# A change to a kernel

A Trainium2 kernel in raw Bass. Each change is traced through the code before it is run; then its result is given, and at the end why.

## The inputs

From the reference program:

~~~python
kernel_name = 'mk_cond_resid_d4_seqx_r4_e3e60c'
~~~

The reference program's inputs, by name, type and shape:

~~~text
x: float32 [8, 256, 1024]
itok_B_0_4: int32 [8]
condB_codebook: float32 [8]
itok_B_0_2: int32 [8]
itok_B_0_7: int32 [8]
L0_cond_weight: float32 [1024, 1024]
L0_cond_lora_A: float32 [5, 1024, 32]
L0_cond_lora_B_w: float32 [1024, 32]
L1_cond_weight: float32 [1024, 1024]
L1_cond_scale_log: float32 [1024, 8, 1]
L1_cond_lora_A: float32 [64, 1024]
L1_cond_lora_B: float32 [1024, 64]
L2_cond_W: float32 [1024, 1024]
L2_cond_lora_A: float32 [5, 1024, 32]
L2_cond_lora_B_w: float32 [1024, 32]
L3_cond_W: float32 [1024, 1024]
L3_cond_Wr: float32 [8, 1024]
L3_cond_A: float32 [8, 16, 1024]
L3_cond_B: float32 [8, 1024, 16]
~~~

## The kernel

This version passes the check below. Parts that the changes do not touch are left out, as marked.

~~~python
from contextlib import ExitStack
from math import factorial
import concourse.bass as bass
from concourse import mybir
ALU = mybir.AluOpType
ACT = mybir.ActivationFunctionType
AX = mybir.AxisListType
F32 = mybir.dt.float32
F32R = mybir.dt.float32r
I32 = mybir.dt.int32
U32 = mybir.dt.uint32
P = 128
LOG2E = 1.4426950408889634
LN2_HIGH = 0.693359375
LN2_LOW = -2.12194440054690583e-4
ROUND = 1.5 * (1 << 23)
EXP_TERMS = 8
EXP_LOW, EXP_HIGH = -87.0, 88.0
BANK = 512
class Chain:
    def __init__(self, eng, sem):
        self.eng, self.sem, self.n = eng, sem, 0
    def __call__(self, instruction):
        instruction.then_inc(self.sem, 1)
        self.n = self.n + 1
        self.eng.wait_ge(self.sem, self.n)
def build(nc, x, lab0, codebook, lab2, lab7, W0, A0, B0, W1, scale_log, A1, B1, W2, A2, B2, W3, Wr, A3, B3, out):
    BATCH, SEQ, D = x.shape
    LABELS, _, R = A0.shape
    R1 = A1.shape[0]
    E, RE, _ = A3.shape
    ER = E * RE
    KT = D // P
    G1 = scale_log.shape[1]
    LEVELS = codebook.shape[0]
    TILES = BATCH * SEQ // P
    PER_BATCH = SEQ // P
    C_H, C_LOGIT, C_LOW2 = D, D + ER, D + ER + E
    C_ALL = C_LOW2 + LABELS * R
    NR = ER + E
    assert (D, PER_BATCH, D // G1, ER, KT, LEVELS, R1, R) == (1024, 2, P, P, 8, 8, 64, 32)
    C_A = D + R
    PASSES = 3 * KT + 2
    B2_PASS, U_PASS = KT - 1, 3 * KT + 1
    HALF = KT // 2
    OFF = 2 * R
    SEL = (0, OFF + C_LOW2)
    W_TILE = C_LOW2 + 2 * R
    PART = W_TILE // 3
    Q = 32
    QUARTERS = P // Q
    SEL_PITCH = OFF + C_LOW2 + 2 * R
    def thirds(width):
        part = -(-width // 6) * 2
        return [(n * part, min(width, (n + 1) * part)) for n in range(3)]
    def pass_of(t):
        return t if t < B2_PASS else t + 1
    def splits(t):
        return t + 1 if t <= 2 * KT else t + 2
    with ExitStack() as ctx:
        def sb(name, shape, dt=F32):
            return ctx.enter_context(nc.sbuf_tensor(name, shape, dt))
        def sem(name):
            return ctx.enter_context(nc.semaphore(name))
        ident = sb("ident", [P, P])
        bp = sb("bp", [2 * R, C_ALL])
        bs = sb("bs", [P, KT, 2 * R], F32R)
        scale, rscale = sb("scale", [P, KT, G1]), sb("rscale", [P, KT, G1])
        exp_t, exp_n = sb("exp_t", [P, 2, KT, G1]), sb("exp_n", [P, KT, G1], I32)
        book = sb("book", [P, LEVELS])
        steps = sb("steps", [P, LEVELS])
        thr = sb("thr", [P, LEVELS])
        tmp8 = sb("tmp8", [P, 2 * LEVELS])
        labi = sb("labi", [1, 2 * BATCH], I32)
        labf = sb("labf", [1, 4 * BATCH])
        labu = sb("labu", [1, 2 * BATCH], I32)
        lab7i = sb("lab7i", [P, BATCH], I32)
        lab7f = sb("lab7f", [P, BATCH])
        iota_i = sb("iota_i", [P, E], I32)
        iota_f = sb("iota_f", [P, E])
        bias7 = sb("bias7", [P, BATCH, E])
        def place(name, at, shape, dt=F32):
            with ExitStack() as spot:
                if at:
                    spot.enter_context(nc.sbuf_tensor(f"{name}_at", [P, at // 4], F32))
                return spot.enter_context(nc.sbuf_tensor(name, shape, dt))
        T_LO = 42240
        hg_hi, hg_lo = place("hg_hi", 0, [P, KT, C_LOW2], F32R), place("hg_lo", T_LO, [P, KT, C_LOW2], F32R)
        w0_raw = place("w0_raw", T_LO, [P, KT, C_LOW2])
        hc_hi, hc_lo = place("hc_hi", 0, [P, KT, C_ALL], F32R), place("hc_lo", T_LO, [P, KT, C_ALL], F32R)
        h_hi, h_lo = place("h_hi", 0, [P, KT, SEL_PITCH], F32R), place("h_lo", T_LO, [P, KT, SEL_PITCH], F32R)
        q = place("q", 37120, [P, KT, P])
        ldelta = [place("ldelta0", T_LO + 37120, [P, D]), place("ldelta1", 196608, [P, D])]
        g = place("g", 84480, [P, KT, C_LOW2])
        cres = place("cres", 84480, [P, KT, C_ALL])
        a_hi, a_lo = place("a_hi", 121600, [P, D], F32R), place("a_lo", 125696, [P, D], F32R)
        bst = place("bst", 129792, [P, D], F32R)
        qtmp = place("qtmp", 133888, [P, KT, P])
        w_hi, w_lo = place("w_hi", 137984, [P, 2, KT, P], F32R), place("w_lo", 146176, [P, 2, KT, P], F32R)
        w_st = place("w_st", 154368, [P, 2, KT, P])
        a2_raw = place("a2_raw", 154368, [P, KT, LABELS * R])
        a_t = place("a_t", 162816, [P, KT, C_A])
        a0_raw = place("a0_raw", 154368, [P, KT, LABELS * R])
        low_hi = place("low_hi", 154368, [P, KT, LABELS * R], F32R)
        tsel_h, tsel_l = place("tsel_h", 159488, [P, 2, P], F32R), place("tsel_l", 160512, [P, 2, P], F32R)
        a0_hi = place("a0_hi", 126720, [P, KT, LABELS * R], F32R)
        a0_lo = place("a0_lo", 131840, [P, KT, LABELS * R], F32R)
        low_lo = place("low_lo", 162816, [P, KT, LABELS * R], F32R)
        x_st = place("x_st", 167936, [P, 2, D])
        xt = place("xt", 176128, [P, KT, P])[:]
        xt_hi, xt_lo = place("xt_hi", 180224, [P, 2, KT, P], F32R), place("xt_lo", 188416, [P, 2, KT, P], F32R)
        b3_raw = place("b3_raw", 196608, [P, KT, E, RE])
        b3_hi, b3_lo = place("b3_hi", 137984, [P, D], F32R), place("b3_lo", 146176, [P, D], F32R)
        vb_hi, vb_lo = place("vb_hi", 92672, [P, C_LOW2], F32R), place("vb_lo", 97312, [P, C_LOW2], F32R)
# ... lines 115 to 121 left out
        top_i = place("top_i", 114880, [P, 8], U32)
        def row(n, rows=slice(0, P), width=D):
            return a_t[rows, n, 0:width]
        a3_st, wr_st, b1_st, b2_st, a1_st = row(6), row(7, slice(0, E)), row(5), row(4, width=KT * R), row(3)
        b1_dup = b1_st.rearrange("p (k u r) -> p k u r", k=KT, u=2)
        b2_raw = b2_st.rearrange("p (k r) -> p k r", k=KT)
        acc = ctx.enter_context(nc.psum_tensor("acc", [P, 2, 3 * BANK], F32))
        aux = ctx.enter_context(nc.psum_tensor("aux", [P, 2 * BANK], F32))
        def in_banks(slot, h, c0, c1):
            lead = (OFF, 0)[h]
            for bank in range(3):
                a, b = max(c0, bank * PART - lead), min(c1, (bank + 1) * PART - lead)
                if a < b:
                    at = bank * BANK + a + lead - bank * PART
                    yield acc[:, slot, at:at + b - a], a, b
        def in_bank(slot, h, c0, c1):
            (where, _, _), = in_banks(slot, h, c0, c1)
            return where
        def v_columns(slot):
            return acc[:, slot, 0:2 * R] if slot == 0 else in_bank(slot, 1, C_LOW2, W_TILE)
        w3_in = [sem(f"w3_in{k}") for k in range(KT)]
        small_in, tables_in, a3_in, a2_in = sem("small_in"), sem("tables_in"), sem("a3_in"), sem("a2_in")
# ... lines 144 to 163 left out
        w_split = sem("w_split")
# ... lines 165 to 170 left out
        ld_ready = sem("ld_ready")
        ld_eye = sem("ld_eye")
        v_ready = sem("v_ready")
        n_ready = sem("n_ready")
        w1e_done = sem("w1e_done")
# ... lines 176 to 197 left out
        GLINKS = 10
        WARM, BRIDGE = 14, 16
        SELS = 4
        x_rows = x.rearrange("b s d -> (b s) d")
        out_rows = out.rearrange("b s d -> (b s) d")
        def slices(w):
            return w.rearrange("(k p) i -> p k i", p=P)
        WRITTEN = (tuple(range(KT)), tuple(range(KT)), tuple(reversed(range(KT))), tuple(range(KT)))
        def table_count(stage, k):
            return KT * stage + WRITTEN[stage].index(k) + 1
        def read_order(p):
            if p == 2 * KT:
                return tuple(reversed(range(KT)))
            if p == 2 * KT + 1:
                return tuple(reversed(range(KT - 1))) + (KT - 1,)
            return tuple(range(KT))
        def wait_used(eng, p, k):
            at = read_order(p).index(k)
            if at < KT - 1:
                eng.wait_ge(h_used, (KT - 1) * p + at + 1)
            else:
                eng.wait_ge(acc_done, p + 1)
        def a_block(m, ks=slice(0, KT)):
            return a_t[:, ks, 0:D].rearrange("p k (a f) -> p k a f", a=QUARTERS)[:, :, :, bass.ds(m * Q, Q)]
        def quartered(w):
            return w.rearrange("p k (a q) -> p k a q", a=QUARTERS)
        def tile_schedule(eng, tile):
            tile(0, 0, 0, False, True)
            tile(1, 0, 1, True, True)
            with eng.Fori(1, BATCH - 1) as b:
                for h in range(2):
                    tile(b * 2 + h, b, h, True, True)
            tile(TILES - 2, BATCH - 1, 0, True, True)
            tile(TILES - 1, BATCH - 1, 1, True, False)
            tile(TILES, BATCH, 0, True, None)
        a3_tiles = [(k, min(KT, k + 3)) for k in range(0, KT, 3)]
        def w3_at(k):
            return acc[:, 1, 0:D] if k % 2 else aux[:, :]
        def a3_at(bank, k0, k1):
            return acc[:, min(bank, 1), 2 * BANK:2 * BANK + (k1 - k0) * NR].rearrange("p (k c) -> p k c", k=k1 - k0)
        block = ctx.enter_context(nc.Block())
        @block.sync
        def _(sp):
            for h in range(2):
                sp.sem_inc(out_done[h], 32)
            def load_w2(t):
                if t >= 2:
                    sp.wait_ge(w_split, splits(t - 2))
                sp.dma_start(w_st[:, t % 2], slices(W2)[:, :, t * P:(t + 1) * P]).then_inc(w_in[t % 2], 16)
            def load_w1(n):
                sp.dma_start(row(n), W1[n * P:(n + 1) * P, :]).then_inc(w1_in[n], 16)
            for k in range(KT):
                sp.dma_start(g[:, :, k * P:(k + 1) * P], slices(W3)[:, :, k * P:(k + 1) * P]).then_inc(w3_in[k], 16)
# ... lines 251 to 257 left out
            for u in range(2):
                sp.dma_start(b1_dup[:, :, u], B1.rearrange("(k p) r -> p k r", p=P)).then_inc(lora_in, 16)
                sp.dma_start(row(3, slice(u * R1, (u + 1) * R1)), A1).then_inc(lora_in, 16)
            load_w1(0)
            load_w1(1)
# ... lines 263 to 281 left out
            load_w1(7)
            sp.wait_ge(w_split, splits(KT - 1))
            for l in range(LABELS):
                sp.dma_start(a2_raw[:, :, l * R:(l + 1) * R], A2[l].rearrange("(k p) r -> p k r", p=P)).then_inc(a2_in, 16)
            for k in range(KT):
                wait_used(sp, KT, k)
                sp.dma_start(w0_raw[:, k, 0:D], W0[k * P:(k + 1) * P, :]).then_inc(w0_in[k], 16)
                sp.dma_start(w0_raw[:, k, D:C_A], B0[k * P:(k + 1) * P, :]).then_inc(w0_in[k], 16)
            sp.wait_ge(w1e_done, KT)
            for e in range(E):
                sp.dma_start(b3_raw[:, :, e], B3[e].rearrange("(k p) r -> p k r", p=P)).then_inc(b3_in, 16)
            sp.wait_ge(a2_done, KT)
            for l in range(LABELS):
                for a in range(QUARTERS):
                    sp.dma_start(a0_raw[a * Q:(a + 1) * Q, :, l * R:(l + 1) * R],
                                 A0[l].rearrange("(a k q) r -> a q k r", a=QUARTERS, q=Q)[a]).then_inc(a0_in, 16)
            sp.wait_ge(w_split, splits(3 * KT - 1))
            sp.wait_ge(u_done, 1)
            def load_x(h, row):
                for a in range(QUARTERS):
                    f0 = a * (D // QUARTERS)
                    sp.dma_start(x_st[a * Q:(a + 1) * Q, h].rearrange("r (c f) -> r c f", c=QUARTERS),
                                 x_rows[bass.ds(row, P), f0:f0 + D // QUARTERS].rearrange("(c r) f -> r c f", r=Q)
                                 ).then_inc(x_in[h], 16)
            for t in range(2):
                load_x(t, t * P)
            BANK_2 = [list(in_banks(h, h, 0, D))[2][1] for h in range(2)]
            def tile_io(t, h, load, store):
                if load:
                    sp.wait_ge(x_tr, t * 2 + 2)
                    load_x(h, t * P + 2 * P)
                if store:
                    for bank in range(2):
                        sp.wait_ge(o_act[bank], t + 1)
                    c = BANK_2[h]
                    sp.dma_start(out_rows[bass.ds(t * P, P), 0:c], out_sb[:, h, 0:c]).then_inc(out_done[h], 16)
                    sp.wait_ge(o_dve, t + 1)
                    sp.dma_start(out_rows[bass.ds(t * P, P), c:D], out_sb[:, h, c:D]).then_inc(out_done[h], 16)
# ... lines 320 to 326 left out
            for t in range(TILES - 4, TILES):
                tile_io(t, t % 2, False, True)
            for h in range(2):
                sp.wait_ge(out_done[h], 32 * (TILES // 2 + 1))
        @block.gpsimd
        def _(pool):
            def add_eye(tile, m):
                return pool.tensor_tensor(tile[:, m, :], tile[:, m, :], ident[:], ALU.add)
            pool.memset(ident[:], 0.0).then_inc(made, 1)
            pool.wait_ge(made, 1)
            pool.affine_select(out=ident[:], in_=ident[:], compare_op=ALU.not_equal, fill=1.0, base=0,
                               pattern=[[-1, P]], channel_multiplier=1).then_inc(made, 1)
            pool.iota(iota_i[:], pattern=[[1, E]], base=0, channel_multiplier=0).then_inc(made, 1)
            pool.wait_ge(made, 3)
            pool.memset(a_lo[R1:2 * R1].bitcast(F32), 0.0).then_inc(a1_zero, 1)
            pool.wait_ge(a1_zero, 1)
            def eye_w2(t):
                pool.wait_ge(w_in[t % 2], 16 * (t // 2 + 1))
                add_eye(w_st[:, t % 2], t).then_inc(w_eye, 1)
            def eye_delta(n):
                pool.wait_ge(v_ready, n + 1)
                at = ldelta[n % 2][:, n * P:(n + 1) * P]
                pool.tensor_tensor(at, at, ident[:], ALU.add).then_inc(ld_eye, 1)
            def eye_w0(k):
                pool.wait_ge(w0_in[k], 32)
                at = w0_raw[:, k, k * P:(k + 1) * P]
                pool.tensor_tensor(at, at, ident[:], ALU.add).then_inc(w0_eye, 1)
            for k in range(KT):
                pool.wait_ge(w3_in[k], 16)
                add_eye(g[:, :, k * P:(k + 1) * P], k).then_inc(w3_eye, 1)
                if k == 0:
                    eye_w2(0)
            eye_w2(1)
            for n in range(4):
                eye_w2(n + 2)
                eye_delta(n)
            eye_w2(6)
            eye_w2(7)
            eye_delta(4)
            for k in range(KT):
                eye_w0(k)
            for n in (5, 6, 7):
                eye_delta(n)
            def label(which, b):
                return pool.value_load(labu[0:1, bass.ds(b + which * BATCH, 1)], min_val=0, max_val=LABELS - 1)
            def select(h, c, label_, parts):
                for dst, src in zip((h_hi, h_lo), parts):
                    pool.tensor_copy(dst[:, :, SEL[h] + c:SEL[h] + c + R],
                                     src[:, :, bass.ds(label_ * R, R)]).then_inc(sel_ready, 1)
            def select_both(h, l0, l2):
                select(h, 0, l0, (a0_hi, a0_lo))
                select(h, R, l2, (low_hi, low_lo))
            def twice(ap, rows):
                return ap.unsqueeze(1).to_broadcast([rows, 2, ap.shape[-1]])
            def mixer(l2, h):
                for ts, c, rows in ((tsel_h, c_hi, P), (tsel_l, c_lo, 2 * R)):
                    pool.tensor_copy(ts[0:rows, h].rearrange("p (u c) -> p u c", u=2)[:, :, R:2 * R],
                                     twice(c[0:rows, bass.ds(l2 * R, R)], rows)).then_inc(tsel_ready, 1)
            pool.wait_ge(w_split, splits(KT - 1))
            for n, ts in enumerate((tsel_h, tsel_l)):
                pool.memset(ts[:].bitcast(F32), 0.0).then_inc(zeroed, 1)
            pool.wait_ge(zeroed, 2)
            for n, (h, rows) in enumerate(((0, slice(0, 2 * R)), (1, slice(0, 2 * R)), (0, slice(2 * R, P)),
                                           (1, slice(2 * R, P)))):
                pool.tensor_copy(tsel_h[rows, h].rearrange("p (u c) -> p u c", u=2),
                                 twice(ident[rows, rows], 2 * R)).then_inc(eyed, 1)
                pool.wait_ge(eyed, n + 1)
            pool.wait_ge(tables, 2)
            first_l0, first_l2 = label(0, 0), label(1, 0)
            pool.wait_ge(a0_done, 1)
            pool.wait_ge(acc_done, PASSES)
            select(0, 0, first_l0, (a0_hi, a0_lo))
            pool.wait_ge(low_done, 1)
            select(0, R, first_l2, (low_hi, low_lo))
            pool.wait_ge(h_ready, 4 * KT)
            select_both(1, first_l0, first_l2)
            pool.wait_ge(vb_done, 5)
            for h in range(2):
                mixer(first_l2, h)
            with pool.Fori(1, BATCH) as b:
# ... lines 407 to 415 left out
        def _(act):
            act.sem_inc(acc_free, 2)
            def w_high(t, src, dst=None):
                dst = w_hi[:, t % 2] if dst is None else dst
                act.copy(dst, src).then_inc(w_hi_done, 1)
            def w2_high(t):
                act.wait_ge(w_eye, t + 1)
                w_high(t, w_st[:, t % 2])
            for k in range(KT):
                act.wait_ge(w3_t, k + 1)
                act.copy(hg_hi[:, k, 0:D], w3_at(k)).then_inc(split_hi, 1)
                if k == 0:
                    w2_high(0)
                if k in (0, 1):
                    act.wait_ge(a3_t, k + 1)
                    for bank in ((0, 1), (2,))[k]:
                        k0, k1 = a3_tiles[bank]
                        act.copy(hg_hi[:, k0:k1, C_H:C_LOW2], a3_at(bank, k0, k1)).then_inc(a3_hd, 1)
            w2_high(1)
            act.wait_ge(lora_in, 64)
            act.copy(a_hi[:], a1_st).then_inc(a1_hd, 1)
            act.wait_ge(b1_t, 1)
            act.mul(bst[:], aux[:, :], 0.5).then_inc(b1_hd, 1)
            act.wait_ge(small_in, 64)
            act.mul(bs[:, :, 0:R], b2_raw, 0.5).then_inc(b2_hd, 1)
            def copy_delta(n):
                act.wait_ge(ld_done, n + 1)
                if n >= 2:
                    act.wait_ge(w1e_done, n - 1)
                act.copy(ldelta[n % 2][:], aux[:, :]).then_inc(ld_ready, 1)
            def normalise(n):
                act.wait_ge(v_ready, n + 1)
                act.wait_ge(tables, 1)
                for gr in range(G1):
                    at = a_t[:, n, gr * P:(gr + 1) * P]
                    act.activation(at, at, ACT.Copy, scale=rscale[:, n, gr:gr + 1]).then_inc(n_ready, 1)
            def evacuate(dst, slot, row0, rows, width):
                parts = thirds(width)
                part = parts[0][1]
                banks = acc[row0:row0 + rows, slot, :].rearrange("p (n c) -> p n c", n=3)
                even = 3 if width == 3 * part else 2
                last = act.copy(dst[:, 0:even * part].rearrange("p (n c) -> p n c", n=even), banks[:, 0:even, 0:part])
                if even == 2:
                    last.then_inc(acc_part, 1)
                    last = act.copy(dst[:, 2 * part:width], banks[:, 2, 0:width - 2 * part])
                last.then_inc(acc_free, 1)
            def w2_step(t):
                act.wait_ge(acc_done, pass_of(t - 2) + 1)
                w2_high(t)
            def w1_high(n):
                act.wait_ge(w1_t, n + 1)
                act.wait_ge(acc_done, pass_of(KT + n - 2) + 1)
                w_high(n, aux[:, :].rearrange("p (k o) -> p k o", k=KT))
            def out_g(m):
                p = pass_of(m)
                act.wait_ge(acc_done, p + 1)
                evacuate(g[:, m, :], p % 2, 0, P, C_LOW2)
            def out_a(n):
                p = pass_of(KT + n)
                act.wait_ge(acc_done, p + 1)
                evacuate(a_t[:, n, :], p % 2, 0, P, C_A)
            def w0_high(k):
                act.wait_ge(w0_eye, k + 1)
                wait_used(act, KT, k)
                act.copy(hg_hi[:, k, 0:C_A], w0_raw[:, k, 0:C_A]).then_inc(split_hi, 1)
            copy_delta(0)
            w2_step(2)
            out_g(0)
            normalise(0)
            copy_delta(1)
            w2_step(3)
            out_g(1)
            normalise(1)
            copy_delta(2)
            w2_step(4)
            out_g(2)
            w2_step(5)
            out_g(3)
            normalise(2)
            copy_delta(3)
            w2_step(6)
            out_g(4)
            normalise(3)
            copy_delta(4)
            w2_step(7)
            out_g(5)
            out_g(6)
            normalise(4)
            copy_delta(5)
            act.wait_ge(acc_done, B2_PASS + 1)
            evacuate(bp[R:2 * R, :], B2_PASS % 2, 0, R, C_LOW2)
            w1_high(0)
            for k in range(6):
                w0_high(k)
            out_g(7)
            for k in range(6, KT):
                w0_high(k)
            w1_high(1)
            normalise(5)
            copy_delta(6)
            out_a(0)
            w1_high(2)
            out_a(1)
            w1_high(3)
            normalise(6)
            copy_delta(7)
            out_a(2)
            w1_high(4)
            out_a(3)
            normalise(7)
            w1_high(5)
            out_a(4)
            w1_high(6)
            out_a(5)
            w1_high(7)
            out_a(6)
            def a_high(t):
                act.wait_ge(acc_done, t)
                w_high(t, a_block(t - 2 * KT), quartered(w_hi[:, t % 2]))
            act.wait_ge(acc_done, 2 * KT)
            act.wait_ge(acc_free, 2 + 2 * KT)
            w_high(0, a_block(0, slice(0, KT - 1)), quartered(w_hi[:, 0, 0:KT - 1]))
            act.wait_ge(acc_part, KT + 1)
            act.wait_ge(a2_in, 16 * LABELS)
            act.wait_ge(w1e_done, KT)
            for k in WRITTEN[2]:
                wait_used(act, 2 * KT, k)
                act.copy(hc_hi[:, k, 0:C_LOW2], g[:, k, :]).then_inc(split_hi, 1)
                act.copy(hc_hi[:, k, C_LOW2:], a2_raw[:, k, :]).then_inc(a2_hd, 1)
            out_a(7)
            act.wait_ge(acc_free, 2 + 2 * KT + 1)
            w_high(0, a_block(0, slice(KT - 1, KT)), quartered(w_hi[:, 0, KT - 1:KT]))
            act.mul(bs[:, :, 0:R], a_t[:, :, D:C_A], 0.5).then_inc(u_hd, 1)
            a_high(2 * KT + 1)
            def out_c(m, slot):
                evacuate(cres[:, m, :], slot, 0, P, C_ALL)
            with act.Fori(0, KT // 2 - 1) as i:
                for h in range(2):
# ... lines 554 to 557 left out
            act.wait_ge(a0_in, 16 * LABELS * QUARTERS)
            act.copy(a0_hi[:], a0_raw[:]).then_inc(a0_hd, 1)
            act.wait_ge(acc_done, 3 * KT)
            out_c(6, 1)
            act.wait_ge(b3_t, 1)
            act.copy(b3_hi[:], aux[:, :]).then_inc(b3_hd, 1)
            def x_high(t, h, half):
                act.wait_ge(x_tr, t * 2 + (half + 1))
                ks = slice(half * HALF, (half + 1) * HALF)
                act.copy(xt_hi[:, h, ks, :], xt[:, ks, :]).then_inc(x_hd, 1)
            x_high(0, 0, 0)
            x_high(0, 0, 1)
            act.wait_ge(acc_done, 3 * KT + 1)
            out_c(7, 0)
            act.wait_ge(acc_free, 2 + 3 * KT + 1)
            act.copy(low_hi[:], cres[:, :, C_LOW2:]).then_inc(low_hd, 1)
            for k in WRITTEN[3]:
                wait_used(act, U_PASS, k)
                act.copy(h_hi[:, k, OFF:OFF + C_LOW2], cres[:, k, 0:C_LOW2]).then_inc(split_hi, 1)
            act.wait_ge(acc_done, PASSES)
            evacuate(bp[0:R, :], 1, R, R, C_ALL)
            def split_bp():
                act.wait_ge(bp_added, 2)
                act.wait_ge(h_ready, 4 * KT)
                for half in range(2):
                    act.copy(c_hi[half * 2 * R:half * 2 * R + R, :], bp[0:R, C_LOW2:C_ALL]).then_inc(vb_hd, 1)
                for half in range(2):
                    act.copy(vb_hi[half * 2 * R:(half + 1) * 2 * R, :], bp[:, 0:C_LOW2]).then_inc(vb_hd, 1)
            def tile(t, b, h, finish, ahead):
                if finish:
                    act.wait_ge(v_tr, t)
                    act.copy(vt[:], aux[:, BANK:BANK + P]).then_inc(v_hd, 1)
                if ahead:
                    if finish:
                        act.wait_ge(main_done, t)
                    x_high(t + 1, 1 - h, 0)
                if finish:
                    act.wait_ge(mix_done, t)
                    act.copy(vm[:], aux[:, BANK + P:BANK + 2 * P]).then_inc(m_hd, 1)
                    act.wait_ge(d_ready, t)
                    act.activation(gate[:, 24:25], gate[:, 25:26], ACT.Exp).then_inc(e_ready, 1)
# ... lines 599 to 602 left out
                if finish:
                    act.wait_ge(g_tr, t)
                    act.copy(hgt_h[:], aux[:, BANK + 2 * P:BANK + 3 * P]).then_inc(g_hd, 1)
                    act.wait_ge(out_done[1 - h], (b + h) * 32)
                    for bank, (where, c0, c1) in enumerate(list(in_banks(1 - h, 1 - h, 0, D))[:2]):
                        act.wait_ge(o_done, t * 3 + (bank - 2))
                        act.copy(out_sb[:, 1 - h, c0:c1], where).then_inc(o_act[bank], 1)
            tile_schedule(act, tile)
        @block.vector
        def _(dve):
            link = Chain(dve, dve_chain)
            def w_low(t, src, count, dst=None, high=None):
                dst, high = (w_lo[:, t % 2], w_hi[:, t % 2]) if dst is None else (dst, high)
                dve.wait_ge(w_hi_done, count)
                dve.tensor_tensor(dst, src, high.bitcast(F32), ALU.subtract).then_inc(w_split, 1)
            def w2_low(t):
                w_low(t, w_st[:, t % 2], t + 1)
# ... lines 620 to 643 left out
            link(dve.tensor_scalar(book[:], book[:], tmp8[:, 10:11], None, ALU.mult))
            link(dve.tensor_tensor(thr[:, 0:7], book[:, 0:7], book[:, 1:8], ALU.add))
            link(dve.tensor_scalar(thr[:, 0:7], thr[:, 0:7], 0.5, None, ALU.mult))
            link(dve.tensor_tensor(steps[:, 0:7], book[:, 1:8], book[:, 0:7], ALU.subtract))
            def th(j):
                return thr[:, j:j + 1]
            link(dve.tensor_tensor(th(1), th(1), th(3), ALU.min))
            link(dve.tensor_tensor(th(5), th(5), th(3), ALU.max))
            link(dve.tensor_tensor(th(0), th(0), th(1), ALU.min))
            link(dve.tensor_tensor(th(6), th(6), th(5), ALU.max))
            link(dve.tensor_scalar(th(2), th(2), th(1), th(3), ALU.max, ALU.min))
            link(dve.tensor_scalar(th(4), th(4), th(3), th(5), ALU.max, ALU.min))
            xs, n_f, r_, p_ = scale[:], rscale[:], exp_t[:, 0], exp_t[:, 1]
            link(dve.tensor_scalar(xs, xs, EXP_LOW, EXP_HIGH, ALU.max, ALU.min))
            link(dve.tensor_scalar(n_f, xs, LOG2E, ROUND, ALU.mult, ALU.add))
            link(dve.tensor_scalar(n_f, n_f, ROUND, None, ALU.subtract))
            link(dve.scalar_tensor_tensor(out=r_, in0=n_f, scalar=-LN2_HIGH, in1=xs, op0=ALU.mult, op1=ALU.add))
            link(dve.scalar_tensor_tensor(out=r_, in0=n_f, scalar=-LN2_LOW, in1=r_, op0=ALU.mult, op1=ALU.add))
            link(dve.tensor_scalar(p_, r_, 1.0 / factorial(EXP_TERMS), None, ALU.mult))
            for d in range(EXP_TERMS - 1, 0, -1):
                link(dve.scalar_tensor_tensor(out=p_, in0=p_, scalar=1.0 / factorial(d), in1=r_,
                                              op0=ALU.add, op1=ALU.mult))
            link(dve.tensor_scalar(p_, p_, 1.0, None, ALU.add))
            link(dve.tensor_scalar(n_f, n_f, 127.0, float(1 << 23), ALU.add, ALU.mult))
            link(dve.tensor_copy(exp_n[:], n_f))
            link(dve.tensor_tensor(xs, p_, exp_n[:].bitcast(F32), ALU.mult))
            dve.reciprocal(rscale[:], xs).then_inc(tables, 1)
            def labels():
# ... lines 672 to 674 left out
                link(dve.tensor_scalar(labf[:, nb:], labf[:, 0:nb], 0.0, float(LABELS), ALU.is_lt, ALU.mult))
                link(dve.tensor_tensor(labf[:, 0:nb], labf[:, 0:nb], labf[:, nb:], ALU.add))
                link(dve.tensor_scalar(labf[:, 0:nb], labf[:, 0:nb], 0.0, LABELS - 1.0, ALU.max, ALU.min))
                dve.tensor_copy(labu[:], labf[:, 0:nb]).then_inc(tables, 1)
                dve.wait_ge(made, 3)
                link(dve.tensor_copy(iota_f[:], iota_i[:]))
                link(dve.tensor_copy(lab7f[:], lab7i[:]))
                for b in range(BATCH):
                    last = dve.tensor_scalar(bias7[:, b, :], iota_f[:], lab7f[:, b:b + 1], 5.0, ALU.is_equal, ALU.mult)
                link(last)
            def split_b2():
                dve.wait_ge(b2_hd, 1)
                dve.scalar_tensor_tensor(out=bs[:, :, R:], in0=b2_raw, scalar=0.5, in1=bs[:, :, 0:R].bitcast(F32),
                                         op0=ALU.mult, op1=ALU.subtract).then_inc(b2_done, 1)
            def quantise(x, part, steps_=None):
                n = a_t[:, x, 0:D].rearrange("p (k i) -> p k i", k=KT)
                if part == 0:
                    dve.wait_ge(n_ready, G1 * (x + 1))
                    link(dve.tensor_scalar(q[:], n, th(0), steps[:, 0:1], ALU.is_gt, ALU.mult))
                for j in steps_ or ((1, 2), (3, 4), (5, 6))[part]:
                    link(dve.tensor_scalar(qtmp[:], n, th(j), steps[:, j:j + 1], ALU.is_gt, ALU.mult))
                    link(dve.tensor_tensor(q[:], q[:], qtmp[:], ALU.add))
                if part == 2:
                    link(dve.scalar_tensor_tensor(out=n, in0=q[:], scalar=book[:, 0:1],
                                                  in1=scale[:, x, :].unsqueeze(2).to_broadcast([P, KT, P]),
                                                  op0=ALU.add, op1=ALU.mult))
                    dve.wait_ge(ld_eye, x + 1)
                    dve.tensor_tensor(row(x), row(x), ldelta[x % 2][:], ALU.add).then_inc(w1e_done, 1)
            def add_delta(x):
                dve.wait_ge(w1_in[x], 16)
                dve.wait_ge(ld_ready, x + 1)
                dve.tensor_tensor(row(x), row(x), ldelta[x % 2][:], ALU.add).then_inc(v_ready, 1)
            def add_bp(rows, slot, psum_rows, width):
                for bank, (c0, c1) in enumerate(thirds(width)):
                    last = dve.tensor_tensor(bp[rows, c0:c1], acc[psum_rows, slot, bank * BANK:bank * BANK + c1 - c0],
                                             bp[rows, c0:c1], ALU.add)
                    if bank < 2:
                        last.then_inc(bp_part, 1)
                last.then_inc(bp_added, 1)
            def w1_low(n):
                w_low(n, aux[:, :].rearrange("p (k o) -> p k o", k=KT), KT + n + 1)
            def w0_low(k):
                dve.wait_ge(split_hi, KT + k + 1)
                dve.tensor_tensor(hg_lo[:, k, 0:C_A], w0_raw[:, k, 0:C_A], hg_hi[:, k, 0:C_A].bitcast(F32),
                                  ALU.subtract).then_inc(h_ready, 1)
            w2_low(2)
            add_delta(0)
            split_b2()
            quantise(0, 0)
            quantise(0, 1)
            w2_low(3)
            add_delta(1)
            quantise(0, 2)
# ... lines 728 to 745 left out
            dve.wait_ge(acc_part, B2_PASS + 1)
            add_bp(slice(R, 2 * R), B2_PASS % 2, slice(R, 2 * R), C_LOW2)
            w1_low(0)
            w0_low(0)
# ... lines 750 to 776 left out
            def a_low(ks, count):
                w_low(0, a_block(0, ks), count, quartered(w_lo[:, 0, ks]), quartered(w_hi[:, 0, ks]))
# ... lines 779 to 798 left out
            dve.wait_ge(b3_hd, 1)
            dve.tensor_tensor(b3_lo[:], aux[:, :], b3_hi[:].bitcast(F32), ALU.subtract).then_inc(b3_done, 1)
            def x_turn(t, h, half, load):
                dve.wait_ge(x_in[h], 16 * QUARTERS * load)
                if not isinstance(t, int) or t:
                    dve.wait_ge(x_hd, t * 2 + (half - 1))
                    dve.wait_ge(x_split, t * 2 + (half - 1))
                dve.sem_inc(x_seen, 1)
                ks = slice(half * HALF, (half + 1) * HALF)
                dve.transpose(xt.rearrange("p k (c r) -> p c k r", r=Q)[:, :, ks].bitcast(U32),
                              x_st[:, h].rearrange("p (c k q) -> p c k q", c=QUARTERS, q=Q)[:, :, ks].bitcast(U32)
                              ).then_inc(x_tr, 1)
            def x_low(t, h, half):
                dve.wait_ge(x_hd, t * 2 + (half + 1))
                ks = slice(half * HALF, (half + 1) * HALF)
                dve.tensor_tensor(xt_lo[:, h, ks, :], xt[:, ks, :],
                                  xt_hi[:, h, ks, :].bitcast(F32), ALU.subtract).then_inc(x_split, 1)
# ... lines 816 to 833 left out
            def split_bp():
                dve.wait_ge(vb_hd, 2)
                dve.tensor_tensor(c_lo[0:R], bp[0:R, C_LOW2:C_ALL], c_hi[0:R].bitcast(F32), ALU.subtract).then_inc(vb_done, 1)
                dve.wait_ge(vb_hd, 3)
                dve.tensor_tensor(vb_lo[0:2 * R], bp[:, 0:C_LOW2], vb_hi[0:2 * R].bitcast(F32),
                                  ALU.subtract).then_inc(vb_done, 1)
            def tile(t, b, h, finish, ahead):
# ... lines 841 to 882 left out
                if finish:
# ... lines 884 to 888 left out
                    where, c0, c1 = list(in_banks(s, s, 0, D))[2]
                    dve.tensor_copy(out_sb[:, s, c0:c1], where).then_inc(o_dve, 1)
            base = link.n
            tile_schedule(dve, tile)
        @block.tensor
        def _(pe):
            def turn_tile(dst, src):
                return pe.transpose(dst, src, ident[0:src.shape[0], 0:src.shape[0]])
            TABLES = ((hg_hi, hg_lo), (hg_hi, hg_lo), (hc_hi, hc_lo))
            WIDTHS = (C_LOW2, C_A, C_ALL)
            def tile_of(stage, k, at, slot, pairs, banks=(0, 1, 2)):
                pe.wait_ge(h_ready, table_count(stage, k))
                if stage == 2:
                    pe.wait_ge(a2_done, WRITTEN[2].index(k) + 1)
                for n, (a, b) in enumerate(pairs):
                    for bank in banks:
                        c0, c1 = thirds(WIDTHS[stage])[bank]
                        last = pe.matmul(acc[0:a.shape[-1], slot, bank * BANK:bank * BANK + c1 - c0],
                                         a[:, k, :], b[:, k, c0:c1], start=(at == 0 and n == 0),
                                         stop=(at == KT - 1 and n == len(pairs) - 1), skip_group_check=True)
                if 2 in banks:
                    last.then_inc(h_used if at < KT - 1 else acc_done, 1)
            def three_pairs(stage, h):
                hi, lo = TABLES[stage]
                return (w_hi[:, h], hi), (w_hi[:, h], lo), (w_lo[:, h], hi)
            def small_pass(stage, p):
                hi, lo = TABLES[stage]
                for at, k in enumerate(read_order(p)):
                    tile_of(stage, k, at, p % 2, ((bs, hi), (bs[:, :, 0:R], lo)))
            def turn_w3(k):
                pe.wait_ge(w3_eye, k + 1)
                if k >= 2:
                    pe.wait_ge(h_ready, k - 1)
                for n in range(KT):
                    last = turn_tile(w3_at(k)[:, n * P:(n + 1) * P], g[:, n, k * P:(k + 1) * P])
                last.then_inc(w3_t, 1)
            pe.wait_ge(made, 2)
            for _ in range(WARM):
                turn_tile(acc[:, 0, 2 * BANK:2 * BANK + P], ident[:])
            turn_w3(0)
            def turn_a3(tiles):
                for c0, c1, st in ((0, ER, a3_st), (ER, NR, wr_st)):
                    for bank in tiles:
                        k0, k1 = a3_tiles[bank]
                        for k in range(k0, k1):
                            last = turn_tile(a3_at(bank, k0, k1)[:, k - k0, c0:c1], st[:, k * P:(k + 1) * P])
                last.then_inc(a3_t, 1)
            for _ in range(BRIDGE):
                turn_tile(acc[:, 0, 2 * BANK:2 * BANK + P], ident[:])
            pe.wait_ge(a3_in, 32)
            turn_a3((0, 1))
            pe.wait_ge(w_split, 1)
            tile_of(0, 0, 0, 0, three_pairs(0, 0), (0, 1))
            for k in range(KT):
# ... lines 943 to 951 left out
                if k == KT - 1:
                    pe.wait_ge(lora_in, 64)
                    pe.wait_ge(h_ready, KT - 1)
                    for n in range(KT):
                        last = turn_tile(aux[:, n * P:(n + 1) * P], b1_dup[:, n].rearrange("p u r -> p (u r)"))
                    last.then_inc(b1_t, 1)
                tile_of(0, k, k, 0, three_pairs(0, 0), (0, 1, 2) if k else (2,))
            def delta(n):
                if n == 0:
                    pe.wait_ge(b1_done, 1)
                    pe.wait_ge(a1_zero, 1)
                    pe.wait_ge(a1_done, 1)
                elif n < 6:
                    pe.wait_ge(ld_ready, n)
                else:
                    pe.wait_ge(w_split, splits(KT + 2 * n - 11))
                for a, first in ((a_hi, True), (a_lo, False)):
                    for bank in range(2):
                        cols = slice(bank * BANK, (bank + 1) * BANK)
                        last = pe.matmul(aux[:, cols], bst[:, n * P:(n + 1) * P], a[:, cols], start=first, stop=not first,
                                         skip_group_check=True)
                last.then_inc(ld_done, 1)
            def turn_w1(n):
                pe.wait_ge(w1e_done, n + 1)
                if n in (0, 2, 4):
                    pe.wait_ge(ld_ready, 6 + n // 2)
                else:
                    pe.wait_ge(w_split, splits(KT + n - 1))
                for k in range(KT):
                    last = turn_tile(aux[:, k * P:(k + 1) * P], a_t[:, n, k * P:(k + 1) * P])
                last.then_inc(w1_t, 1)
            DELTA_FIRST = {3: 2, 4: 3, 5: 4, 7: 5}
            DELTA_AT = {(1, 1): 0, (1, 6): 1, (9, 6): 6, (11, 6): 7}
            TURN_W1_AT = 3
            def one_pass(stage, p, t):
                pe.wait_ge(w_split, splits(t))
                pe.wait_ge(acc_free, p + 1)
                for at, k in enumerate(read_order(p)):
                    if (p, at) in DELTA_AT:
                        delta(DELTA_AT[p, at])
                    if at == TURN_W1_AT and KT <= p < 2 * KT:
                        turn_w1(p - KT)
                    if at == KT - 1 and p == 2 * KT + 1:
                        pe.wait_ge(w_split, splits(t) + 1)
                    tile_of(stage, k, at, p % 2, three_pairs(stage, t % 2))
            for p in range(1, 2 * KT + 1):
                if p in DELTA_FIRST:
                    delta(DELTA_FIRST[p])
                if p == B2_PASS:
                    pe.wait_ge(b2_done, 1)
                    pe.wait_ge(acc_free, p + 1)
                    small_pass(0, p)
                    continue
                if p == B2_PASS + 2:
                    pe.wait_ge(bp_added, 1)
                one_pass(0 if p <= KT else 1, p, p if p < B2_PASS else p - 1)
            one_pass(2, 2 * KT + 1, 2 * KT)
            with pe.Fori(0, KT // 2 - 1) as i:
                for h in range(2):
                    m = i * 2 + h
                    pe.wait_ge(w_split, m + 2 * KT + 3)
                    pe.wait_ge(acc_free, m + 2 * KT + 3)
                    for k in range(KT):
                        tile_of(2, k, k, h, three_pairs(2, (h + 1) % 2))
            pe.wait_ge(b3_in, 16 * E)
            pe.wait_ge(w_split, splits(2 * KT - 1))
            for k in range(KT):
                last = turn_tile(aux[:, k * P:(k + 1) * P], b3_raw[:, k].rearrange("p e r -> p (e r)"))
            last.then_inc(b3_t, 1)
            one_pass(2, 3 * KT, 3 * KT - 1)
# ... lines 1022 to 1024 left out
            def three(dst, a, b, start=False, stop=False):
                (ah, al), (bh, bl) = a, b
                for n, (p, q) in enumerate(((ah, bh), (ah, bl), (al, bh))):
                    last = pe.matmul(dst, p, q, start=start and n == 0, stop=stop and n == 2, skip_group_check=True)
                return last
            def tile(t, b, h, finish, ahead):
                s = 1 - h
                def products(k, slot, banks):
                    for n, (a, b) in enumerate(((xt_hi, h_hi), (xt_hi, h_lo), (xt_lo, h_hi))):
                        for bank in banks:
                            c0 = (0, OFF)[slot] + bank * PART
                            last = pe.matmul(acc[:, slot, bank * BANK:bank * BANK + PART],
                                             a[:, slot, k, :], b[:, k, c0:c0 + PART],
                                             start=(k == 0 and n == 0), stop=False, skip_group_check=True)
                    return last
                if ahead is not None:
                    pe.wait_ge(x_split, t * 2 + 2)
                    if finish:
                        if isinstance(t, int) and t == 1:
                            pe.wait_ge(bp_added, 2)
                            pe.wait_ge(b3_done, 1)
# ... lines 1046 to 1055 left out
                for k in range(KT):
# ... lines 1057 to 1062 left out
                    if finish and k == 0:
                        pe.wait_ge(v_out, t)
                        turn_tile(aux[:, BANK:BANK + P], v_sb[:].rearrange("p u c -> p (u c)")).then_inc(v_tr, 1)
                    if finish and k == 2:
                        pe.wait_ge(v_split, t)
# ... lines 1068 to 1096 left out
_INS = ['x', 'itok_B_0_4', 'condB_codebook', 'itok_B_0_2', 'itok_B_0_7', 'L0_cond_weight', 'L0_cond_lora_A',
        'L0_cond_lora_B_w', 'L1_cond_weight', 'L1_cond_scale_log', 'L1_cond_lora_A', 'L1_cond_lora_B',
        'L2_cond_W', 'L2_cond_lora_A', 'L2_cond_lora_B_w', 'L3_cond_W', 'L3_cond_Wr', 'L3_cond_A', 'L3_cond_B']
def kernel(**inputs):
# ... lines 1101 to 1106 left out
    for name in _INS:
        a = _np.ascontiguousarray(inputs[name])
        arrays[f"in_{name}_dram"] = a
        args.append(nc.dram_tensor(f"in_{name}_dram", a.shape, _mybir.dt.from_np(a.dtype), kind="ExternalInput").ap())
    shape = inputs['x'].shape
    args.append(nc.dram_tensor("out_0_dram", shape, _mybir.dt.float32, kind="ExternalOutput").ap())
# ... lines 1113 to 1116 left out
~~~

## The check

Each version is built for the chip and then run in the instruction-level simulator with its race detector on. The run must end, and the outputs must be finite and agree with the reference within bounds. A version can fail by a data race, a semaphore race, a deadlock, NaN or inf, wrong values, a read of memory that it has not written, or a refusal by the build. The simulator fills memory that was never written with NaN and refuses most reads of bytes that still belong to an earlier tile.

## Change 1, to the kernel above

~~~diff
--- before.py
+++ after.py
@@ -51,7 +51,7 @@
     QUARTERS = P // Q
     SEL_PITCH = OFF + C_LOW2 + 2 * R
     def thirds(width):
-        part = -(-width // 6) * 2
+        part = min(-(-width // 6) * 2, BANK) if width < C_ALL else BANK
         return [(n * part, min(width, (n + 1) * part)) for n in range(3)]
     def pass_of(t):
         return t if t < B2_PASS else t + 1
@@ -90,7 +90,12 @@
         hc_hi, hc_lo = place("hc_hi", 0, [P, KT, C_ALL], F32R), place("hc_lo", T_LO, [P, KT, C_ALL], F32R)
         h_hi, h_lo = place("h_hi", 0, [P, KT, SEL_PITCH], F32R), place("h_lo", T_LO, [P, KT, SEL_PITCH], F32R)
         q = place("q", 37120, [P, KT, P])
-        ldelta = [place("ldelta0", T_LO + 37120, [P, D]), place("ldelta1", 196608, [P, D])]
+        ldelta0, ldelta1 = place("ldelta0", T_LO + 37120, [P, D]), place("ldelta1", 196608, [P, D])
+        ldelta_tail = place("ldelta_tail", 33792, [P, 2, T_LO // 4])
+        def ldelta(n):
+            return ldelta_tail[:, :, 0:BANK] if n == 6 else halves((ldelta0, ldelta1)[n % 2][:])
+        def halves(w):
+            return w.rearrange("p (u c) -> p u c", u=2)
         g = place("g", 84480, [P, KT, C_LOW2])
         cres = place("cres", 84480, [P, KT, C_ALL])
         a_hi, a_lo = place("a_hi", 121600, [P, D], F32R), place("a_lo", 125696, [P, D], F32R)
@@ -345,7 +350,7 @@
                 add_eye(w_st[:, t % 2], t).then_inc(w_eye, 1)
             def eye_delta(n):
                 pool.wait_ge(v_ready, n + 1)
-                at = ldelta[n % 2][:, n * P:(n + 1) * P]
+                at = ldelta(n)[:, n * P // BANK, n * P % BANK:n * P % BANK + P]
                 pool.tensor_tensor(at, at, ident[:], ALU.add).then_inc(ld_eye, 1)
             def eye_w0(k):
                 pool.wait_ge(w0_in[k], 32)
@@ -440,9 +445,9 @@
             act.mul(bs[:, :, 0:R], b2_raw, 0.5).then_inc(b2_hd, 1)
             def copy_delta(n):
                 act.wait_ge(ld_done, n + 1)
-                if n >= 2:
+                if n >= 2 and n != 6:
                     act.wait_ge(w1e_done, n - 1)
-                act.copy(ldelta[n % 2][:], aux[:, :]).then_inc(ld_ready, 1)
+                act.copy(ldelta(n), halves(aux[:, :])).then_inc(ld_ready, 1)
             def normalise(n):
                 act.wait_ge(v_ready, n + 1)
                 act.wait_ge(tables, 1)
@@ -511,15 +516,15 @@
             for k in range(6, KT):
                 w0_high(k)
             w1_high(1)
+            copy_delta(6)
             normalise(5)
-            copy_delta(6)
             out_a(0)
             w1_high(2)
             out_a(1)
             w1_high(3)
             normalise(6)
+            out_a(2)
             copy_delta(7)
-            out_a(2)
             w1_high(4)
             out_a(3)
             normalise(7)
@@ -699,11 +704,11 @@
                                                   in1=scale[:, x, :].unsqueeze(2).to_broadcast([P, KT, P]),
                                                   op0=ALU.add, op1=ALU.mult))
                     dve.wait_ge(ld_eye, x + 1)
-                    dve.tensor_tensor(row(x), row(x), ldelta[x % 2][:], ALU.add).then_inc(w1e_done, 1)
+                    dve.tensor_tensor(halves(row(x)), halves(row(x)), ldelta(x), ALU.add).then_inc(w1e_done, 1)
             def add_delta(x):
                 dve.wait_ge(w1_in[x], 16)
                 dve.wait_ge(ld_ready, x + 1)
-                dve.tensor_tensor(row(x), row(x), ldelta[x % 2][:], ALU.add).then_inc(v_ready, 1)
+                dve.tensor_tensor(halves(row(x)), halves(row(x)), ldelta(x), ALU.add).then_inc(v_ready, 1)
             def add_bp(rows, slot, psum_rows, width):
                 for bank, (c0, c1) in enumerate(thirds(width)):
                     last = dve.tensor_tensor(bp[rows, c0:c1], acc[psum_rows, slot, bank * BANK:bank * BANK + c1 - c0],
@@ -981,7 +986,7 @@
                     last = turn_tile(aux[:, k * P:(k + 1) * P], a_t[:, n, k * P:(k + 1) * P])
                 last.then_inc(w1_t, 1)
             DELTA_FIRST = {3: 2, 4: 3, 5: 4, 7: 5}
-            DELTA_AT = {(1, 1): 0, (1, 6): 1, (9, 6): 6, (11, 6): 7}
+            DELTA_AT = {(1, 1): 0, (1, 6): 1, (10, 0): 6, (12, 0): 7}
             TURN_W1_AT = 3
             def one_pass(stage, p, t):
                 pe.wait_ge(w_split, splits(t))
~~~

### Trace

1. The hunks, in diff order.
   - `thirds`: the part becomes 512 for width C_ALL. This touches PSUM `acc` columns, `evacuate`, `add_bp`, and `acc_part` counts.
   - `ldelta`: becomes a function, with `ldelta_tail` at byte 33792 for n == 6; `halves` is added.
   - `eye_delta`: index in (half, column) form.
   - `copy_delta`: the `w1e_done` wait is dropped for n == 6, and the copy is in halves.
   - ACT order: `copy_delta(6)` before `normalise(5)`, and `out_a(2)` before `copy_delta(7)`.
   - `quantise` and `add_delta`: operands in halves.
   - `DELTA_AT`: deltas 6 and 7 move from (9,6), (11,6) to (10,0), (12,0).

2. Sizes. `T_LO` is 42240 and `cres` runs from 84480 to `a0_hi` at 126720, so KT·C_ALL·4 = 42240 and C_ALL = 1320. `a_hi` at 121600 follows `g`, so KT·C_LOW2·4 = 37120 and C_LOW2 = 1160. `a0_hi` to `a0_lo` is 5120 bytes, so LABELS·R = 160. C_A = 1024 + 32 = 1056.

3. `thirds`. Width 1160 gives 388, 388, 384; width 1056 gives 352 three times; both are unchanged. Width 1320 goes from 440 three times to 512, 512, 296. A 512-column fp32 output fills one PSUM bank exactly, within the matmul rule the Trainium skill's PSUM page states. Matmul, `evacuate` and `add_bp` all use the same function, so the columns agree.

4. Does `evacuate` change its signalling? For 1320, `width == 3 * part` is now false (1536), so `even` is 2: the first copy increments `acc_part` and the second `acc_free`. The wait `acc_part >= KT + 1` counts eight g evacuations and one bp, all before any C_ALL evacuation, so it is still met by the same increments. A consumer of the first copy's columns (0 to 1023) that waits only on `acc_free` has its completion too, by FIFO order: the increment sits on ACT's later copy. ACT reads `cres[:, k, 0:C_LOW2]` after `acc_free` 2 + 3·KT + 1, while the earlier g reads also waited on `acc_part`. The waits of DVE's C_ALL consumers lie in left-out lines. This remains a possible weakness.

5. Shapes in halves. `ldelta_tail` is [P, 2, 10560] floats, and `[:, :, 0:BANK]` is [P, 2, 512], matching `halves(row(x))` and `halves(aux[:, :])`. For n = 6 the eye sits at column 768: half 1, columns 256 to 383. For n = 3 it is half 0, columns 384 to 511. All indices are within bounds, and the place ends at 33792 + 84480 = 118272.

6. Which bytes does ldelta(6) use? Half 0 is 33792 to 35840; half 1 is 33792 + 42240 = 76032 to 78080. `hg_hi` is [P, KT, 1160] from 0, so row k = 7 is 32480 to 37120. `w0_high(7)` writes `hg_hi[:, 7, 0:C_A]`, bytes 32480 to 36704. Half 0 therefore lies on columns 328 to 839 of that row. Half 1 minus `T_LO` is also 33792, so it lies on `hg_lo[:, 7, 328:840]`. The value 33792 equals 8·1056·4, the end of a table with pitch C_A, but the table's pitch is C_LOW2.

7. Is row 7 dead by then? ACT runs `w0_high` for k = 6, 7 before `copy_delta(6)`. Stage 1 covers p = 9 to 16, with `TABLES[1] = (hg_hi, hg_lo)` and columns 0 to 1055, and `read_order` includes 7 in every pass. Delta 6 is issued at (10, 0), so row 7 is still to be read in passes 10 to 16. The rows are live.

8. The deposit itself. `copy_delta(6)` waits `ld_done >= 7`, which PE raises after pass 9's matmuls. Pass 9 has waited for `h_ready` of k = 7, so DVE's `w0_low(7)` is ordered too. In pass 10, `turn_w1(2)` at `at == 3` waits `ld_ready >= 6 + 1 = 7`, so the k = 7 read follows the copy. The copy alone is ordered with PE, yet pass 10 then multiplies delta data as W0's split, giving wrong products.

9. The later writer. Pool's `eye_delta(6)` waits only `v_ready >= 7`, then reads and writes half 1, columns 256 to 383: `hg_lo[:, 7, 584:712]`. Does anything order that write with PE's reads of `hg_lo[:, 7, ...]`?
   - Before the write: `v_ready` 7 comes from DVE's `add_delta(6)`, which must precede ACT's `normalise(6)`. ACT runs `normalise(6)` before `out_a(2)`, its wait for pass 11 to finish. So DVE cannot have learnt from ACT's later work that pass 11's row 7 was read.
   - After the write: pass 11 needs `w_split` splits(10) = 11, that is `w1_low(2)`, and `turn_w1(3)` needs `w1e_done` 4. Neither carries `ld_eye` 7. A printed PE wait that does is `turn_w1(6)`, needing `w1e_done >= 7`, in pass 14.
   
   So the Pool write and the pass 11 read of the same `hg_lo` bytes are unordered by any printed line. DVE's exact place for `add_delta(6)` is in left-out lines, but the bracket above holds unless a hidden DVE wait names `acc_done`.

10. Does the moved order hang first? At (10, 0), PE needs `acc_free >= 11`: 2 plus passes 0 to 8, all evacuated by `out_g(7)`, which ACT runs before `copy_delta(6)`. It also needs `w_split` splits(9) = 10, `w1_low(1)`, after `w1_high(1)`, again earlier on ACT. At (12, 0) it needs `acc_free >= 13`, met by `out_a(0)` and `out_a(1)`, and splits(11) = 12 from `w1_high(3)`; both precede `copy_delta(7)`. No cycle shows in the printed lines.

11. Is `aux` reused safely? `delta(6)` waits `splits(KT + 1)` = 10, so `w1_low(1)` has read the turned W1 block; `delta(7)` waits `splits(11)` = 12 likewise. `turn_w1(2)` and `turn_w1(4)` wait for `ld_ready` 7 and 8. That closes `aux`. Dropping `w1e_done` for n = 6 is harmless for `ldelta0`, which delta 6 no longer uses.

12. Weighing. The certain fault is the aliasing of ldelta(6) with live row 7 of the W0 tables. It would give wrong values at the end, but before that Pool's identity add, and DVE's surrounding reads, run beside PE's passes with no semaphore between. The race detector should meet that during the run, ahead of the output comparison. The forecast is a data race, with wrong values as the alternative if the detector sees an ordering in the left-out lines.

Verdict before the run: it fails with a data race (chance of passing: 4 in 100).

### Result

The version read memory that it had not written, or went out of bounds.

~~~text
RuntimeError: Attempt to read data for sbuf tensor hg_hi (id: 25) accessed memory that's potentially conflicting with
  - ldelta_tail (line 86, 
~~~

## Trying a fix

Steps 6 and 7 found this: the refused read of hg_hi meets ldelta_tail at 33792; the message is cut after "line 86". A repair must pack W0's tables at pitch C_A, freeing both tails. An acc_part wait is added before step 4's printed cres read.

~~~diff
--- before.py
+++ after.py
@@ -87,5 +87,6 @@
         T_LO = 42240
         hg_hi, hg_lo = place("hg_hi", 0, [P, KT, C_LOW2], F32R), place("hg_lo", T_LO, [P, KT, C_LOW2], F32R)
-        w0_raw = place("w0_raw", T_LO, [P, KT, C_LOW2])
+        w0_raw = place("w0_raw", T_LO, [P, KT, C_A])
+        hw0_hi, hw0_lo = place("hw0_hi", 0, [P, KT, C_A], F32R), place("hw0_lo", T_LO, [P, KT, C_A], F32R)
         hc_hi, hc_lo = place("hc_hi", 0, [P, KT, C_ALL], F32R), place("hc_lo", T_LO, [P, KT, C_ALL], F32R)
         h_hi, h_lo = place("h_hi", 0, [P, KT, SEL_PITCH], F32R), place("h_lo", T_LO, [P, KT, SEL_PITCH], F32R)
@@ -483,5 +484,5 @@
                 act.wait_ge(w0_eye, k + 1)
                 wait_used(act, KT, k)
-                act.copy(hg_hi[:, k, 0:C_A], w0_raw[:, k, 0:C_A]).then_inc(split_hi, 1)
+                act.copy(hw0_hi[:, k, 0:C_A], w0_raw[:, k, 0:C_A]).then_inc(split_hi, 1)
             copy_delta(0)
             w2_step(2)
@@ -576,4 +577,5 @@
             out_c(7, 0)
             act.wait_ge(acc_free, 2 + 3 * KT + 1)
+            act.wait_ge(acc_part, 2 * KT + 1)
             act.copy(low_hi[:], cres[:, :, C_LOW2:]).then_inc(low_hd, 1)
             for k in WRITTEN[3]:
@@ -721,5 +723,5 @@
             def w0_low(k):
                 dve.wait_ge(split_hi, KT + k + 1)
-                dve.tensor_tensor(hg_lo[:, k, 0:C_A], w0_raw[:, k, 0:C_A], hg_hi[:, k, 0:C_A].bitcast(F32),
+                dve.tensor_tensor(hw0_lo[:, k, 0:C_A], w0_raw[:, k, 0:C_A], hw0_hi[:, k, 0:C_A].bitcast(F32),
                                   ALU.subtract).then_inc(h_ready, 1)
             w2_low(2)
@@ -900,5 +902,5 @@
             def turn_tile(dst, src):
                 return pe.transpose(dst, src, ident[0:src.shape[0], 0:src.shape[0]])
-            TABLES = ((hg_hi, hg_lo), (hg_hi, hg_lo), (hc_hi, hc_lo))
+            TABLES = ((hg_hi, hg_lo), (hw0_hi, hw0_lo), (hc_hi, hc_lo))
             WIDTHS = (C_LOW2, C_A, C_ALL)
             def tile_of(stage, k, at, slot, pairs, banks=(0, 1, 2)):
~~~

Packed rows end at 33792 and 76032, where the two halves begin. Packed row k touches only old rows k-1 and k, which ascending pass 8 has released; the descending stage 2 writes also keep clear of unread rows. Eight g, one bp and eight cres evacuations give acc_part 17. The risk is a left-out use of the old tables. A pass is likelier than not. Chance of passing: 72 in 100.

The patched version passed the check.

The pass confirms that W0's tables at pitch `C_A` leave both halves of delta 6 free (not run on a chip). The patch cures the overlap and keeps the change's placement and order. The added `acc_part` wait at 17 is not needed: the `acc_free` wait before it covers both copies of each evacuation by FIFO order. Packing is not the only repair, as the "must" before the run had it: sending delta 6 back to `ldelta0` with its `w1e_done` wait would also avoid this overlap (not run, and DVE's order is partly left out), but gives up part of the change.

## Why change 1 failed

The rule that decides the case is the check's own: most reads, this matmul's among them, are refused where the bytes still belong to another tile. A scratch tile may start inside a table's span if the table's accesses to the shared bytes are over before the scratch is written, and the table does not read those bytes again unless it has first rewritten them after the scratch's last use.

Before the change, delta 6 lay in `ldelta0` at `T_LO` + 37120, where `hg_lo` ends, and its copy waited for `w1e_done` 5, the last use of delta 4 there.

By the code's order, a chip would multiply delta data as W0 weights (not run).

The trace in hindsight. Steps 6 to 8 found the overlap and its certain order. The "wrong products" of step 8 hold for a chip. Step 12 went wrong when it carried them over to the check as "wrong values at the end", which assumes that the simulator hands the overwritten bytes to the matmul. The check refuses such a read, so by the printed order pass 10's k = 7 matmuls end the run.

Step 12 then put the race of step 9 first. Step 9 set Pool's write against pass 11, whereas the refused read comes in pass 10 and follows from the semaphores. By the trace's own ranking, in which what stops the run earliest decides, the refusal came first.

The race of step 9 is absent from the patched version, where delta 6 shares no bytes with the W0 tables. The doubt of step 4 is settled by the printed lines for ACT's own reads: `acc_free` rises on `evacuate`'s second copy, behind the first by FIFO order, so ACT's reads of `cres` are ordered without the added wait.

To carry over. When a scratch buffer is placed by hand after a table, find where each row starts from the table's declared row pitch; the last live byte is the start of the last live row plus the width in use, not the number of rows times that width. If a live row is overwritten through another tensor and the later matmul's read is ordered, expect the checker to refuse that read before any value comparison.
